# A change to a kernel

A Trainium2 kernel in raw Bass. Each change is traced through the code before it is run; then its result is given, and at the end why.

## The inputs

From the reference program:

~~~python
kernel_name = 'mk_gnn_resnorm_d4_gnn_r8_0f7d98'
~~~

The reference program's inputs, by name, type and shape:

~~~text
x: float32 [6250, 128]
src: int32 [100000]
dst: int32 [100000]
edge_type_8: int32 [100000]
edge_weight: float32 [100000]
node_type_8: int32 [6250]
L0_gnn_weights: float32 [4, 128, 128]
L1_gnn_w_comp_k: float32 [8, 4]
L1_gnn_w_basis_k: float32 [4, 16384]
L1_gnn_w_comp_q: float32 [8, 4]
L1_gnn_w_basis_q: float32 [4, 16384]
L1_gnn_w_comp_v: float32 [8, 4]
L1_gnn_w_basis_v: float32 [4, 16384]
L1_gnn_w_comp_a: float32 [8, 4]
L1_gnn_w_basis_a: float32 [4, 16384]
L1_gnn_relation_pri: float32 [8, 8]
L1_gnn_relation_att: float32 [8, 8, 16, 16]
L1_gnn_relation_msg: float32 [8, 8, 16, 16]
L1_gnn_loop_weight: float32 [128, 128]
L1_gnn_bias: float32 [128]
L2_gnn_W_l: float32 [128, 128]
L2_gnn_W_r: float32 [128, 128]
L2_gnn_att: float32 [4, 32]
L2_gnn_bias: float32 [128]
L3_gnn_Wq: float32 [128, 128]
L3_gnn_bq: float32 [128]
L3_gnn_Wk: float32 [128, 128]
L3_gnn_bk: float32 [128]
L3_gnn_Wv: float32 [128, 128]
L3_gnn_bv: float32 [128]
L3_gnn_Wo: float32 [128, 128]
L3_gnn_bo: float32 [128]
~~~

## The kernel

This version passes the check below. Parts that the changes do not touch are left out, as marked.

~~~python
from contextlib import ExitStack
import concourse.bass as bass
from concourse import mybir
ALU = mybir.AluOpType
ACT = mybir.ActivationFunctionType
AX = mybir.AxisListType
F32 = mybir.dt.float32
BF16 = mybir.dt.bfloat16
I32 = mybir.dt.int32
P = 128
N = 6250
E = 100000
D = 128
NBLK = -(-N // P)
NP = NBLK * P
TAIL = N - (NBLK - 1) * P
TYPES = 8
BASES = 4
G = 4
SLOTS = 4
EC = -(-E // (P * G * SLOTS)) * G * SLOTS
# ... lines 22 to 29 stand in the diff
TQ = 104
QT = CH // TQ
SPARE = SLOTS * G
BIG = 1.0e30
EPS = 1e-5
TINY = 1e-16
assert QT * TQ == CH and EC % (G * SLOTS) == 0
# ... lines 37 to 44 left out
def tools(nc, k, ctx, phase):
    def sb(name, shape, dt=F32):
        return ctx.enter_context(nc.sbuf_tensor(f"{phase}_{name}", shape, dt))
    def ps(name, shape, dt=F32):
        return ctx.enter_context(nc.psum_tensor(f"{phase}_{name}", shape, dt))
    def sem(name):
        semaphore = nc.alloc_semaphore(f"{phase}_{name}")
# ... lines 52 to 60 stand in the diff
    chunks, width = onehots.shape[1], onehots.shape[2]
    return nc.vector.tensor_tensor(
        onehots, count[:, 0:width].rearrange("p (a j) -> p a j", a=1).to_broadcast([P, chunks, width]),
        number.rearrange("p (g a) -> p g a", a=1).to_broadcast([P, chunks, width]), ALU.is_equal)
def in_rounds(engine, count, body):
    body(0, True)
    with engine.Fori(1, count) as i:
# ... lines 68 to 70 left out
        sb, ps, sem = tools(nc, k, ctx, "const")
        pool_step = sem("pool_step")
        made = sem("made")
        block = ctx.enter_context(nc.Block())
# ... lines 75 to 91 left out
def load_edges(nc, k, key, fields, rec, keys, prepare):
    with ExitStack() as ctx:
        sb, ps, sem = tools(nc, k, ctx, prepare)
# ... lines 95 to 101 left out
        block = ctx.enter_context(nc.Block())
        @block.sync
        def _(sp):
            sp.wait_ge(padded, 1)
            for n, field in enumerate([key, *fields]):
# ... lines 107 to 109 left out
                sp.dma_start(tile[0:rest, EMAIN:EMAIN + 1],
                             field[EMAIN * P:E].rearrange("(p c) -> p c", c=1)).then_inc(loaded, 16)
# ... lines 112 to 127 left out
def prefill(nc, k, tables, name):
    with ExitStack() as ctx:
        sb, ps, sem = tools(nc, k, ctx, name)
# ... lines 131 to 133 left out
        block = ctx.enter_context(nc.Block())
# ... lines 135 to 139 left out
        def _(sp):
            sp.wait_ge(filled, 1)
            for table in tables:
                sp.dma_start(table[LEAD:LEAD + NSLOT, :].rearrange("(p c) f -> p (c f)", p=P),
                             pad[:].rearrange("p c f -> p (c f)")).then_inc(stored, 16)
                sp.dma_start(table[0:LEAD, :], pad[0:1, 0, :]).then_inc(stored, 16)
            sp.wait_ge(stored, 32 * len(tables))
def histogram(nc, k, keys, counts, name):
    with ExitStack() as ctx:
        sb, ps, sem = tools(nc, k, ctx, name)
# ... lines 150 to 153 left out
        zero = sb("zero", [P, P], BF16)
        total = ps("total", [HIS, P])
        onehots = sem("onehots")
        summed = sem("summed")
        zeroed = sem("zeroed")
        block = ctx.enter_context(nc.Block())
        @block.vector
        def _(dve):
            nc.vector.memset(zero[:], 0.0).then_inc(zeroed, 1)
            with dve.Fori(0, steps) as i:
                for b in range(2):
                    dve.wait_ge(summed, i * 2 + b + 1)
                    here = bass.ds(i * 2 * batch + b * batch, batch)
                    mark(nc, oh_hi[:, b, :, :], k.count, keys[:, 0, here])
                    mark(nc, oh_lo[:, b, :, :], k.count, keys[:, 1, here]).then_inc(onehots, 1)
            dve.wait_ge(summed, 2 * steps + 2)
            nc.vector.tensor_copy(counts[:], total[:])
        @block.tensor
        def _(pe):
            pe.sem_inc(summed, 2)
            pe.wait_ge(zeroed, 1)
            nc.tensor.matmul(total[:], zero[:, 0:HIS], zero[:], start=True, stop=False, skip_group_check=True)
            with pe.Fori(0, steps) as i:
                for b in range(2):
# ... lines 178 to 181 left out
                    last.then_inc(summed, 1)
def place_blocks(nc, k, counts, first_place, o, name):
    with ExitStack() as ctx:
        sb, ps, sem = tools(nc, k, ctx, name)
        edges = sb("edges", [HIS, 1])
        edges_i = sb("edges_i", [HIS, 1], I32)
        chunks_i = sb("chunks_i", [HIS, 1], I32)
        chunks = sb("chunks", [HIS, 1])
# ... lines 190 to 195 left out
        block_f = sb("block_f", [P, CH])
# ... lines 197 to 203 left out
        block = ctx.enter_context(nc.Block())
# ... lines 205 to 209 left out
        def _(pe):
            nc.tensor.transpose(turned[:], k.before[:], k.ident[:]).then_inc(pe_step, 1)
            pe.wait_ge(d, 6)
            nc.tensor.matmul(starts[:], above[0:HIS, 0:HIS], chunks[:], start=True, stop=True).then_inc(pe_step, 1)
# ... lines 214 to 218 left out
        @block.vector
        def _(dve):
            nc.vector.memset(zeros[:], 0.0)
            nc.vector.tensor_reduce(edges[:], counts[:], AX.X, ALU.add).then_inc(d, 1)
            dve.wait_ge(d, 1)
            nc.vector.tensor_scalar(edges_i[:], edges[:], float(P - 1), None, ALU.add).then_inc(d, 1)
# ... lines 225 to 231 stand in the diff
            dve.wait_ge(pe_step, 2)
            nc.vector.tensor_copy(start[:], starts[:]).then_inc(d, 1)
            dve.wait_ge(numbered, 1)
            dve.wait_ge(d, 7)
            nc.vector.tensor_scalar(begun[:], chunk_no[:], start[:], None, ALU.is_ge).then_inc(d, 1)
            nc.vector.tensor_tensor(upto[:], upto[:], counts[:], ALU.subtract).then_inc(d, 1)
            nc.vector.tensor_scalar(start[:], start[:], float(P), float(LEAD), ALU.mult, ALU.add).then_inc(d, 1)
            dve.wait_ge(d, 10)
            nc.vector.tensor_scalar(first_place[:], upto[:], start[:], None, ALU.add)
            dve.wait_ge(pe_step, 3)
            nc.vector.tensor_scalar(block_f[:].rearrange("p (h c) -> p h c", h=2), begun_n[:, :, 0:half], -1.0,
# ... lines 243 to 248 stand in the diff
    with ExitStack() as ctx:
        sb, ps, sem = tools(nc, k, ctx, name)
        oh_hi = sb("oh_hi", [P, SLOTS, G, HIS], BF16)
        oh_lo = sb("oh_lo", [P, SLOTS, G, P], BF16)
        oh_hi_t = sb("oh_hi_t", [HIS, 2, G, P])
        next_sb = sb("next_sb", [HIS, 2, P])
# ... lines 255 to 257 left out
        earlier = sb("earlier", [P, 2, G])
        places = sb("places", [P, SLOTS, G], I32)
# ... lines 260 to 277 left out
        block = ctx.enter_context(nc.Block())
# ... lines 279 to 299 left out
        def _(pe):
# ... lines 301 to 305 left out
            nc.tensor.matmul(next_ps[:, 0:P], k.ident[0:HIS, 0:HIS], first_place[:], start=True, stop=False,
                             skip_group_check=True).then_inc(next_ready, 1)
            pe.wait_ge(onehots, 1)
            turn_onehots(0)
            with pe.Fori(0, groups // SLOTS) as i:
                for s in range(SLOTS):
# ... lines 312 to 315 left out
                    for g in range(G):
                        pe.wait_ge(next_copied, n * G + g + 1)
                        nc.tensor.matmul(next_ps[:, 0:P], oh_hi[:, s, g, :], oh_lo[:, s, g, :], start=False,
                                         stop=False, skip_group_check=True).then_inc(next_ready, 1)
# ... lines 320 to 330 left out
        def _(dve):
            def hot(n, s):
                here = bass.ds(n * G, G)
                mark(nc, oh_hi[:, s, :, :], k.count, keys[:, 0, here])
                mark(nc, oh_lo[:, s, :, :], k.count, keys[:, 1, here]).then_inc(onehots, 1)
# ... lines 336 to 374 left out
def read_order(nc, k, table, o, breaks, ints, floats, name):
    with ExitStack() as ctx:
        sb, ps, sem = tools(nc, k, ctx, name)
# ... lines 378 to 390 left out
        block = ctx.enter_context(nc.Block())
# ... lines 392 to 394 left out
        def _(sp):
            sp.dma_start(lst[:], chunk_major(LEAD)).then_inc(loaded, 16)
            sp.dma_start(prev[:], chunk_major(LEAD - 1)).then_inc(loaded, 16)
            sp.wait_ge(flagged, 2)
            sp.dma_start(breaks[0:NSLOT].rearrange("(q p e) -> p q e", q=QT, e=P), breaks_sb[:]).then_inc(stored, 16)
            sp.dma_start(breaks[NSLOT:NSLOT + P].rearrange("(a b) -> a b", a=1), end[:]).then_inc(stored, 16)
# ... lines 401 to 420 left out
        def _(dve):
# ... lines 422 to 428 left out
            for n, (f, out) in enumerate(fields + [(None, o.begins)]):
# ... lines 430 to 432 left out
                if n == 0:
                    base = o.block_base[:].rearrange("p (a c) -> p a c", a=QT // 4)
                    nc.vector.tensor_tensor(dst, src, base, ALU.subtract).then_inc(done, 1)
# ... lines 436 to 440 left out
def hop(nc, k, o, table_in, table_out, name, tally=None):
    with ExitStack() as ctx:
        sb, ps, sem = tools(nc, k, ctx, name)
        total = sb("total", [P, NBLK, D])
        odd = sb("odd", [P, NBLK, D])
# ... lines 446 to 448 left out
        sums = ps("sums", [P, 2, G, D])
# ... lines 450 to 452 left out
        summed = sem("summed")
        added = sem("added")
# ... lines 455 to 457 left out
        if tally is not None:
            tally_hi = sb("tally_hi", [P, 2, G, HIS], BF16)
            tally_lo = sb("tally_lo", [P, 2, G, P], BF16)
            zero = sb("zero", [P, P], BF16)
            tallies = ps("tallies", [HIS, P])
            zeroed = sem("zeroed")
            marked = sem("marked")
            tallied = sem("tallied")
        block = ctx.enter_context(nc.Block())
        @block.scalar
        def _(act):
            with act.Fori(0, ROUNDS) as i:
                for s in range(SLOTS):
                    act.wait_ge(summed, i * SLOTS + s + 1)
# ... lines 472 to 483 left out
        def _(pe):
            pe.sem_inc(summed, SLOTS)
            if tally is not None:
                pe.sem_inc(tallied, 2)
                pe.wait_ge(zeroed, 1)
                nc.tensor.matmul(tallies[:], zero[:, 0:HIS], zero[:], start=True, stop=False, skip_group_check=True)
            with pe.Fori(0, ROUNDS) as i:
                for s in range(SLOTS):
# ... lines 492 to 494 left out
                    pe.wait_ge(added, (i * SLOTS + s + 1) * G)
# ... lines 496 to 498 left out
                    last.then_inc(summed, 1)
# ... lines 500 to 506 left out
        def _(dve):
# ... lines 508 to 513 left out
            def add(n, b):
                blocks = load_blocks(nc, dve.engine, o.block[:, bass.ds(n * G, G)], G)
                dve.wait_ge(summed, n + SLOTS + 1)
                for g in range(G):
                    dve.wait_ge(added, n * G + g + 2 * G - 1)
                    here = (total, odd)[g % 2][:, bass.ds(blocks[g], 1), :]
                    nc.vector.tensor_tensor(here, here, sums[:, b, g:g + 1, :], ALU.add).then_inc(added, 1)
            dve.sem_inc(added, 2 * G - 1)
            nc.vector.memset(odd[:], 0.0)
            nc.vector.memset(total[:], 0.0).then_inc(added, 1)
            if tally is not None:
                nc.vector.memset(zero[:], 0.0).then_inc(zeroed, 1)
            def a_round(i, first):
                for s in range(SLOTS):
                    b = s % 2
                    n = i * SLOTS + s
                    dve.wait_ge(summed, n + 1)
                    weigh(n, s)
                    if tally is not None:
# ... lines 533 to 535 left out
                        mark(nc, tally_lo[:, b, :, :], k.count, tally[0][:, 1, group]).then_inc(marked, 1)
# ... lines 537 to 541 left out
            dve.wait_ge(added, GROUPS * G + 2 * G)
            nc.vector.tensor_tensor(total[:], total[:], odd[:], ALU.add).then_inc(joined, 1)
            if tally is not None:
                dve.wait_ge(tallied, GROUPS + 2)
# ... lines 546 to 551 left out
def segment_maximum(nc, k, o, breaks, heads, scores, minus, keep, name):
    strips = P // heads
    width = CH // strips
    length = width * P
    with ExitStack() as ctx:
        sb, ps, sem = tools(nc, k, ctx, name)
# ... lines 558 to 581 left out
        block = ctx.enter_context(nc.Block())
        @block.sync
        def _(sp):
            for s in range(strips):
                sp.dma_start(brk[s * heads:(s + 1) * heads, :],
                             breaks[s * length:(s + 1) * length + 1].rearrange("(a l) -> a l", a=1)
                             .to_broadcast([heads, length + 1])).then_inc(loaded, 16)
# ... lines 589 to 622 left out
        def _(dve):
# ... lines 624 to 629 left out
            dve.wait_ge(lined, width + 2)
            dve.wait_ge(loaded, 16 * strips)
            count = [0]
            def stepped(ins):
                count[0] += 1
                ins.then_inc(d, 1)
                dve.wait_ge(d, count[0])
            for step in range(2):
# ... lines 638 to 655 left out
                dve.wait_ge(d, count[0])
# ... lines 657 to 670 left out
            with dve.Fori(0, width // 2) as i:
                for b in range(2):
# ... lines 673 to 678 left out
                    for v in view[1:]:
                        here = v[:, :, c, :].rearrange("p s c h -> p s (c h)")
# ... lines 681 to 685 left out
NBD = NBLK + NBLK % 2
NPD = NBD * P
def score_pass(nc, k, o, index, table, row, head, values_at, store, spread, scores, extra, name):
    heads = D // head
    with ExitStack() as ctx:
        sb, ps, sem = tools(nc, k, ctx, name)
        rows = sb("rows", [P, SLOTS, G, row])
        ring = sb("ring", [P, SLOTS, G], I32)
        onehot = sb("onehot", [P, SLOTS, G, P], BF16)
        onehot_t = sb("onehot_t", [P, 2, G, P], BF16)
        pair = sb("pair", [P, 2, G, D])
# ... lines 697 to 699 left out
        chunks = own.shape[2]
# ... lines 701 to 712 left out
        block = ctx.enter_context(nc.Block())
# ... lines 714 to 745 left out
        def _(sp):
            if store is not None:
# ... lines 748 to 752 left out
                for s in range(SLOTS):
                    sp.wait_ge(kept[s], 16 * ROUNDS)
        @block.tensor
        def _(pe):
            pe.sem_inc(turned_ok, 1)
            pe.sem_inc(spread_ok, 2)
            with pe.Fori(0, ROUNDS) as i:
                for s in range(SLOTS):
                    n = i * SLOTS + s
                    b = s % 2
                    blocks = load_blocks(nc, pe.engine, o.block[:, bass.ds(n * G, G)], G)
# ... lines 764 to 778 left out
        def _(dve):
            def hot(n, s):
                mark(nc, onehot[:, s, :, :], k.count, o.place[:, bass.ds(n * G, G)]).then_inc(hot_ok, 1)
# ... lines 782 to 787 left out
            with dve.Fori(0, ROUNDS) as i:
                for s in range(SLOTS):
                    n = i * SLOTS + s
                    b = s % 2
                    here = bass.ds(n * G, G)
# ... lines 793 to 822 left out
            if extra:
                dve.wait_ge(scored, GROUPS + SLOTS)
                nc.vector.tensor_tensor(top[:, 0:CH, :], scores[:, 0:CH, :], self_score[:, 0:CH, :], ALU.max)
def exponentials(nc, k, tensors, begins, name):
    with ExitStack() as ctx:
        sb, ps, sem = tools(nc, k, ctx, name)
        raised = sem("raised")
        block = ctx.enter_context(nc.Block())
# ... lines 831 to 835 left out
        def _(dve):
            if begins is not None:
                dve.wait_ge(raised, len(tensors))
                t = tensors[-1]
                nc.vector.tensor_tensor(t[:], t[:], begins[:, 0:CH].rearrange("p (c a) -> p c a", a=1)
                                        .to_broadcast([P, CH, t[:].shape[2]]), ALU.mult)
def sum_pass(nc, k, o, store, weights, extras, total, name):
    extra_w = sum(t[:].shape[2] for t in extras)
    width = extra_w + (D if store is not None else 0)
    with ExitStack() as ctx:
# ... lines 846 to 860 stand in the diff
            def _(sp):
                with sp.Fori(0, ROUNDS) as i:
                    for s in range(SLOTS):
                        sp.wait_ge(weighed, i * SLOTS + s + 1)
                        sp.dma_start(values[:, s, :], store[bass.ds(i * SLOTS + s, 1), :, :]
                                     .rearrange("a p f -> p (a f)")).then_inc(loaded[s], 16)
        @block.scalar
        def _(act):
            with act.Fori(0, ROUNDS) as i:
                for s in range(SLOTS):
                    n = i * SLOTS + s
                    act.wait_ge(summed, n + 1)
                    at = width - extra_w
# ... lines 874 to 878 left out
        if store is not None:
            @block.gpsimd
            def _(pool):
                heads = weights[:].shape[2]
                pool.sem_inc(weighed, SLOTS)
                with pool.Fori(0, ROUNDS) as i:
                    for s in range(SLOTS):
                        pool.wait_ge(taken, i * SLOTS + s + 1)
                        pool.wait_ge(loaded[s], i * 16 + 16)
                        nc.gpsimd.tensor_tensor(
                            terms[:, s, :, 0:D].rearrange("p g (h f) -> p g h f", h=heads),
                            values[:, s, :].rearrange("p (g h f) -> p g h f", g=G, h=heads),
                            terms[:, s, :, D:D + heads].rearrange("p g (h a) -> p g h a", a=1)
                            .to_broadcast([P, G, heads, D // heads]), ALU.mult).then_inc(weighed, 1)
# ... lines 893 to 937 stand in the diff
    per_bank = 512 // room
    banks = -(-NBLK // per_bank)
    chunks = SLOTS * G
    assert 3 * width <= room
    with ExitStack() as ctx:
        sb, ps, sem = tools(nc, k, ctx, name)
        terms = sb("terms", [P, 2, chunks, 3, width], BF16)
        rest = sb("rest", [P, 2, chunks, width])
        onehot = sb("onehot", [P, SLOTS, G, P], BF16)
        zero = sb("zero", [P, 512], BF16)
        sums = ps("sums", [P, banks * per_bank, room])
        zeroed = sem("zeroed")
        hot = sem("hot")
        rounded = sem("rounded")
        left = sem("left")
        summed = sem("summed")
        block = ctx.enter_context(nc.Block())
# ... lines 955 to 967 left out
        def _(act):
            def split(r, b):
                act.wait_ge(summed, r * SLOTS + SLOTS)
# ... lines 971 to 973 left out
                for part in range(2):
                    act.wait_ge(left, r * 2 + (part + 1))
                    nc.scalar.copy(terms[:, b, :, part + 1, :], rest[:, b, :, :]).then_inc(rounded, 1)
# ... lines 977 to 979 left out
        def _(pe):
            def a_round(r, b, last):
                for s in range(SLOTS):
                    n = r * SLOTS + s
                    blocks = load_blocks(nc, pe.engine, o.block[:, bass.ds(n * G, G)], G)
                    pe.wait_ge(hot, n + 1)
                    pe.wait_ge(rounded, r * 3 + 3)
                    for g in range(G):
                        product = nc.tensor.matmul(sums[:, bass.ds(blocks[g], 1), 0:3 * width], onehot[:, s, g, :],
                                                   terms[:, b, s * G + g, :, :], start=False, stop=False,
                                                   skip_group_check=True)
                    product.then_inc(summed, 1)
            pe.sem_inc(summed, 2 * SLOTS)
            pe.wait_ge(zeroed, 1)
# ... lines 994 to 998 left out
        def _(dve):
            def leave(r, b, part):
                dve.wait_ge(rounded, r * 3 + (part + 1))
# ... lines 1002 to 1007 left out
                last.then_inc(left, 1)
            def a_round(r, b, last):
                for s in range(SLOTS):
                    n = r * SLOTS + s
                    dve.wait_ge(summed, n + SLOTS + 1)
                    mark(nc, onehot[:, s, :, :], k.count, o.place[:, bass.ds(n * G, G)]).then_inc(hot, 1)
                    if s % 2 == 0 and not last:
                        leave(r + 1, 1 - b, s // 2)
            nc.vector.memset(zero[:], 0.0).then_inc(zeroed, 1)
# ... lines 1017 to 1019 left out
            dve.wait_ge(summed, GROUPS + 2 * SLOTS)
            nc.vector.tensor_reduce(total[:], sums[:, 0:NBLK, 0:3 * width].rearrange("p b (a f) -> p b f a", a=3),
                                    AX.X, ALU.add)
def weigh_and_sum(nc, k, o, index, table, spread, total, name):
    heads = 8
    row = 2 * D + heads
    with ExitStack() as ctx:
        sb, ps, sem = tools(nc, k, ctx, name)
        rows = sb("rows", [P, SLOTS, G, row])
        ring = sb("ring", [P, SLOTS, G], I32)
        onehot = sb("onehot", [P, 2, G, P], BF16)
        onehot_f = sb("onehot_f", [P, 2, G, P])
        onehot_t = sb("onehot_t", [P, 2, G, P], BF16)
        pair = sb("pair", [P, 2, G, D])
        score = sb("score", [P, 2, G, heads])
        weight = sb("weight", [P, 2, G, heads])
        terms = sb("terms", [P, 2, G, D])
        turned = ps("turned", [P, 2, 2 * G, P], BF16)
        own = ps("own", [P, 2, G, D])
        sums = ps("sums", [P, 2, G, D])
# ... lines 1040 to 1050 left out
        summed = sem("summed")
        added = sem("added")
        d = sem("d")
        block = ctx.enter_context(nc.Block())
        @block.scalar
        def _(act):
# ... lines 1057 to 1063 left out
            def widen(n, b):
                act.wait_ge(summed, n + 1)
                nc.scalar.copy(onehot_f[:, b, :, :], onehot[:, b, :, :]).then_inc(widened, 1)
# ... lines 1067 to 1091 left out
        def _(pe):
            def spread_own(n, b):
                blocks = load_blocks(nc, pe.engine, o.block[:, bass.ds(n * G, G)], G)
# ... lines 1095 to 1109 left out
            pe.sem_inc(summed, 2)
            spread_own(0, 0)
            with pe.Fori(0, ROUNDS) as i:
                for s in range(SLOTS):
# ... lines 1114 to 1118 left out
                    pe.wait_ge(added, (n + 1) * G)
# ... lines 1120 to 1122 left out
                    last.then_inc(summed, 1)
        @block.vector
        def _(dve):
            def hot(n, b):
                mark(nc, onehot[:, b, :, :], k.count, o.place[:, bass.ds(n * G, G)]).then_inc(hot_ok, 1)
            def add(n, b, blocks, g):
                dve.wait_ge(added, n * G + g + 2 * G)
                here = total[:, bass.ds(blocks[g], 1), :]
                nc.vector.tensor_tensor(here, here, sums[:, b, g:g + 1, :], ALU.add).then_inc(added, 1)
            dve.sem_inc(added, 2 * G - 1)
            dve.sem_inc(weighed, SLOTS)
            nc.vector.memset(total[:], 0.0).then_inc(added, 1)
            hot(0, 0)
            def a_round(i, first):
                for s in range(SLOTS):
# ... lines 1138 to 1140 left out
                    if adding:
                        blocks = load_blocks(nc, dve.engine, o.block[:, bass.ds(n * G - 2 * G, G)], G)
# ... lines 1143 to 1151 left out
                    dve.wait_ge(summed, n + 1)
# ... lines 1153 to 1161 left out
                    nc.vector.tensor_tensor(score[:, b, :, :], score[:, b, :, :], rows[:, s, :, 2 * D:row],
                                            ALU.subtract).then_inc(d, 1)
# ... lines 1164 to 1171 left out
                    nc.vector.tensor_tensor(
# ... lines 1173 to 1175 left out
                        .to_broadcast([P, G, heads, D // heads]), ALU.mult).then_inc(weighed, 1)
            in_rounds(dve, ROUNDS, a_round)
            dve.wait_ge(summed, GROUPS + 2)
            for n in (GROUPS - 2, GROUPS - 1):
                blocks = load_blocks(nc, dve.engine, o.block[:, n * G:(n + 1) * G], G)
                for g in range(G):
                    add(n, n % 2, blocks, g)
HEADS1, HEADS2, HEADS3 = 8, 4, 8
PIECE = 10
PIECES = NBD // PIECE
assert PIECES * PIECE == NBD
BATCH = 5
BATCHES = NBD // BATCH
assert BATCHES * BATCH == NBD and BATCHES % 2 == 0
def in_steps(engine, step):
    count = [0]
    def take(instruction):
        count[0] += 1
        instruction.then_inc(step, 1)
        engine.wait_ge(step, count[0])
# ... lines 1196 to 1200 left out
        sb, ps, sem = tools(nc, k, ctx, name)
# ... lines 1202 to 1205 left out
        block = ctx.enter_context(nc.Block())
# ... lines 1207 to 1223 left out
        sb, ps, sem = tools(nc, k, ctx, name)
        loaded = sem("loaded")
        block = ctx.enter_context(nc.Block())
# ... lines 1227 to 1233 left out
def split_parts(nc, k, source, spread, at, name):
    width = source.shape[2]
    with ExitStack() as ctx:
        sb, ps, sem = tools(nc, k, ctx, name)
        rounded = sem("rounded")
        left = sem("left")
        pieces = [slice(n * PIECE, (n + 1) * PIECE) for n in range(PIECES)]
        block = ctx.enter_context(nc.Block())
# ... lines 1242 to 1258 left out
def layernorm(nc, k, x, out, name):
    with ExitStack() as ctx:
        sb, ps, sem = tools(nc, k, ctx, name)
# ... lines 1262 to 1268 left out
        summed = sem("summed")
# ... lines 1270 to 1273 left out
        block = ctx.enter_context(nc.Block())
        spread = lambda t, n: t[:, n * PIECE:(n + 1) * PIECE].rearrange("p (b a) -> p b a", a=1).to_broadcast([P, PIECE, D])
        @block.vector
        def _(dve):
            chain = in_steps(dve, step)
            dve.sem_inc(summed, 2)
            for n in range(PIECES):
                here = x[:, n * PIECE:(n + 1) * PIECE, :]
# ... lines 1282 to 1293 left out
            for n in range(PIECES):
                here = x[:, n * PIECE:(n + 1) * PIECE, :]
# ... lines 1296 to 1313 left out
def polynomial(nc, k, hops, weights, name):
    with ExitStack() as ctx:
        sb, ps, sem = tools(nc, k, ctx, name)
# ... lines 1317 to 1327 left out
        added = sem("added")
        block = ctx.enter_context(nc.Block())
# ... lines 1330 to 1384 left out
        def _(dve):
            dve.sem_inc(added, 2)
            with dve.Fori(0, BATCHES // 2) as i:
                for b in range(2):
                    n = i * 2 + b
                    dve.wait_ge(mixed, n * BATCH + BATCH + 2)
                    here = k.x[:, bass.ds(n * BATCH, BATCH), :]
# ... lines 1392 to 1394 left out
def type_weights(nc, k, node_type, comps, mix, name):
    with ExitStack() as ctx:
        sb, ps, sem = tools(nc, k, ctx, name)
# ... lines 1398 to 1401 left out
        part = sb("part", [P, 2, NBD, 4 * BASES])
# ... lines 1403 to 1406 left out
        block = ctx.enter_context(nc.Block())
# ... lines 1408 to 1418 left out
        def _(dve):
            chain = in_steps(dve, step)
# ... lines 1421 to 1434 left out
        sb, ps, sem = tools(nc, k, ctx, name)
# ... lines 1436 to 1438 left out
        block = ctx.enter_context(nc.Block())
# ... lines 1440 to 1464 left out
def relation_tables(nc, k, bases, att_sb, msg_sb, mix, queries, table, name):
    with ExitStack() as ctx:
        sb, ps, sem = tools(nc, k, ctx, name)
# ... lines 1468 to 1487 left out
        left = sem("left")
        right = sem("right")
        stored = [sem("stored0"), sem("stored1")]
        block = ctx.enter_context(nc.Block())
# ... lines 1492 to 1532 left out
        def _(pe):
# ... lines 1534 to 1542 left out
            def step(n, b, saved):
# ... lines 1544 to 1553 left out
                if not at(n, 0):
                    if not at(n, 1):
                        pe.wait_ge(left, n - 1)
# ... lines 1557 to 1569 left out
            pe.wait_ge(left, NBD - 1)
# ... lines 1571 to 1573 left out
        def _(dve):
# ... lines 1575 to 1579 left out
            def step(n, b, saved):
                for basis in range(BASES):
                    for j, out in enumerate((queries[:, bass.ds(n, 1), :], kv[:, 0:1, :], kv[:, 1:2, :])):
                        part = based[:, j:j + 1, basis, :]
# ... lines 1584 to 1600 left out
def relation_output(nc, k, total, base, loop_w, bias, mix, name):
    pairs = NBD // 2
    with ExitStack() as ctx:
        sb, ps, sem = tools(nc, k, ctx, name)
# ... lines 1605 to 1624 left out
        block = ctx.enter_context(nc.Block())
# ... lines 1626 to 1678 left out
        def _(dve):
            chain = in_steps(dve, step)
# ... lines 1681 to 1683 left out
            for n in range(NBLK):
                part = total[:, n, 0:D].rearrange("p (h f) -> p h f", h=HEADS1)
                over = total[:, n, D:D + HEADS1].rearrange("p (h a) -> p h a", a=1).to_broadcast([P, HEADS1, D // HEADS1])
                nc.vector.tensor_tensor(part, part, over, ALU.mult).then_inc(
# ... lines 1688 to 1691 left out
            def a_pair(n, b):
# ... lines 1693 to 1707 left out
                here = k.x[:, bass.ds(n * 2, 2), :]
# ... lines 1709 to 1714 left out
def project(nc, k, source, w, bias, outputs, name):
    width = w.shape[1]
    with ExitStack() as ctx:
        sb, ps, sem = tools(nc, k, ctx, name)
# ... lines 1719 to 1730 left out
        block = ctx.enter_context(nc.Block())
# ... lines 1732 to 1775 left out
        def _(dve):
            count = 0
            if bias is not None:
# ... lines 1779 to 1782 left out
                if count:
                    dve.wait_ge(scaled, count)
            dve.sem_inc(used, 2)
            with dve.Fori(0, BATCHES // 2) as i:
                for b in range(2):
# ... lines 1788 to 1791 left out
                    for lo, hi, scale, out, add in outputs:
                        here = out[:, bass.ds(n * BATCH, BATCH), :]
# ... lines 1794 to 1808 left out
def self_scores(nc, k, left, right, att_row, scores, name):
    with ExitStack() as ctx:
        sb, ps, sem = tools(nc, k, ctx, name)
        pair = sb("pair", [P, PIECE, D])
        step = sem("step")
        block = ctx.enter_context(nc.Block())
        @block.vector
        def _(dve):
            chain = in_steps(dve, step)
            for n in range(PIECES):
                here = slice(n * PIECE, (n + 1) * PIECE)
# ... lines 1820 to 1827 left out
def attention_output(nc, k, total, left_table, bias, name):
    with ExitStack() as ctx:
        sb, ps, sem = tools(nc, k, ctx, name)
        left = sb("left", [P, NBLK, D])
        bias_row = sb("bias_row", [P, D])
        den = sb("den", [P, NBLK, HEADS2])
        alone = sb("alone", [P, NBLK, HEADS2])
        loaded = sem("loaded")
        step = sem("step")
        block = ctx.enter_context(nc.Block())
        head = D // HEADS2
        @block.sync
        def _(sp):
            sp.dma_start(left[:], left_table[0:NP, :].rearrange("(b p) f -> p b f", p=P)).then_inc(loaded, 16)
            sp.dma_start(bias_row[:], row_on_all(bias)).then_inc(loaded, 16)
# ... lines 1843 to 1850 stand in the diff
            chain(nc.vector.tensor_single_scalar(den[:], den[:], TINY, ALU.max))
            chain(nc.vector.reciprocal(den[:], den[:]))
            dve.wait_ge(loaded, 32)
            for h in range(HEADS2):
# ... lines 1855 to 1861 stand in the diff
            chain(nc.vector.tensor_tensor(x, x, bias_row[:].rearrange("p (a f) -> p a f", a=1)
                                          .to_broadcast([P, NBLK, D]), ALU.add))
def value_rows(nc, k, total, values, table, name):
    with ExitStack() as ctx:
        sb, ps, sem = tools(nc, k, ctx, name)
        rows = sb("rows", [P, NBLK, D + HEADS3])
        rden = sb("rden", [P, NBLK, HEADS3])
# ... lines 1869 to 1871 left out
        block = ctx.enter_context(nc.Block())
        head = D // HEADS3
        @block.vector
        def _(dve):
            chain = in_steps(dve, step)
# ... lines 1877 to 1879 left out
            for h in range(HEADS3):
                f = slice(h * head, (h + 1) * head)
                nc.vector.tensor_tensor(rows[:, :, f], values[:, 0:NBLK, f],
                                        rden[:, :, h:h + 1].to_broadcast([P, NBLK, head]), ALU.mult).then_inc(made, 1)
# ... lines 1884 to 1888 left out
def load_nodes(nc, k, x, hops, name):
    with ExitStack() as ctx:
        sb, ps, sem = tools(nc, k, ctx, name)
# ... lines 1892 to 1894 left out
        block = ctx.enter_context(nc.Block())
# ... lines 1896 to 1899 left out
        def _(sp):
# ... lines 1901 to 1903 left out
            for h in range(3):
                sp.dma_start(hops[h][NP:NPD, :].rearrange("(b p) f -> p b f", p=P),
                             k.x[:, NBLK:NBD, :]).then_inc(loaded, 16)
# ... lines 1907 to 1909 left out
        sb, ps, sem = tools(nc, k, ctx, name)
        block = ctx.enter_context(nc.Block())
# ... lines 1912 to 1915 left out
def graph_network(nc, a, out):
    k = Shared()
    k.semaphores = []
    with ExitStack() as ctx:
        def sb(name, shape, dt=F32):
            return ctx.enter_context(nc.sbuf_tensor(f"k_{name}", shape, dt))
        def dram(name, shape, dt=F32):
            return nc.dram_tensor(name, shape, dt, kind="Internal").ap()
        k.ident = sb("ident", [P, P])
        k.identb = sb("identb", [P, P], BF16)
        k.before = sb("before", [P, P])
        k.count = sb("count", [P, P])
        k.countb = sb("countb", [P, P], BF16)
        k.ones = sb("ones", [P, P])
        k.x = sb("x", [P, NBD, D])
        mix = sb("mix", [P, NBD, 4 * BASES])
        by_src, by_dst = Order(), Order()
# ... lines 1933 to 1941 stand in the diff
        hops = [dram(f"hops{h}", [NPD, D]) for h in range(3)]
        related = dram("related", [TYPES, NPD, 2 * D])
        kept = dram("kept", [GROUPS, P, G * D])
        left_table = dram("left_table", [NPD, D])
        key_table = dram("key_table", [NPD, D])
        value_table = dram("value_table", [NPD, D])
        row_table = dram("row_table", [NPD, 2 * D + HEADS3])
# ... lines 1949 to 1951 left out
        prefill(nc, k, [by_src.sorted, by_dst.sorted], "prefill")
        def sort_edges(o, n, rec, keys, counts, ints, floats):
            with ExitStack() as sort:
                o.block_base = sort.enter_context(nc.sbuf_tensor(f"{n}_block_base", [P, CH], F32))
# ... lines 1956 to 1976 left out
        with ExitStack() as layer:
            scores = layer.enter_context(nc.sbuf_tensor("l1_scores", [P, CH, HEADS1], F32))
            with ExitStack() as first:
                spread = first.enter_context(nc.sbuf_tensor("l1_spread", [P, NBD, 3, D], BF16))
                with ExitStack() as dense:
                    def tmp(name, shape, dt=F32):
                        return dense.enter_context(nc.sbuf_tensor(f"l1_{name}", shape, dt))
# ... lines 1984 to 1987 left out
                                     a["L1_gnn_relation_pri"], att_sb, msg_sb, "l1_relations")
                    relation_tables(nc, k, [a[f"L1_gnn_w_basis_{p}"] for p in "qkv"], att_sb, msg_sb, mix, queries,
                                    related, "l1_tables")
                    split_parts(nc, k, queries[:], spread, 0, "l1_split")
                score_pass(nc, k, by_dst, by_dst.typed, related.rearrange("t n f -> (t n) f"), 2 * D, D // HEADS1, D,
                           kept, spread, scores, None, "l1_score")
# ... lines 1994 to 2000 stand in the diff
        layernorm(nc, k, k.x, None, "norm1")
        free_semaphores(nc, k)
        with ExitStack() as layer:
            scores = layer.enter_context(nc.sbuf_tensor("l2_scores", [P, CH, HEADS2], F32))
            loops = layer.enter_context(nc.sbuf_tensor("l2_loops", [P, CH, HEADS2], F32))
            with ExitStack() as first:
                def tmp(name, shape, dt=F32):
                    return first.enter_context(nc.sbuf_tensor(f"l2_{name}", shape, dt))
                top = tmp("top", [P, CH, HEADS2])
                att_row = tmp("att_row", [P, D])
                with ExitStack() as edges:
                    spread = edges.enter_context(nc.sbuf_tensor("l2_spread", [P, NBD, 3, D + HEADS2], BF16))
                    att_rows = edges.enter_context(nc.sbuf_tensor("l2_att_rows", [P, G * D], F32))
# ... lines 2014 to 2016 left out
                    with ExitStack() as dense:
                        w = dense.enter_context(nc.sbuf_tensor("l2_w", [P, 2 * D], F32))
                        right = dense.enter_context(nc.sbuf_tensor("l2_right", [P, NBD, D], F32))
                        left = dense.enter_context(nc.sbuf_tensor("l2_left", [P, NBD, D], F32))
                        loop_scores = dense.enter_context(nc.sbuf_tensor("l2_loop_scores", [P, NBD, HEADS2], F32))
                        turn_weights(nc, k, [(w[:, 0:D], a["L2_gnn_W_l"]), (w[:, D:2 * D], a["L2_gnn_W_r"])], "l2_turn")
                        project(nc, k, k.x, w[:], None, [(0, D, 1.0, left, False), (D, 2 * D, 1.0, right, False)],
                                "l2_project")
                        load_all(nc, k, [(left_table.rearrange("(b p) f -> p b f", p=P), left[:])], "l2_store")
                        self_scores(nc, k, left, right, att_row[:], loop_scores, "l2_self")
                        split_parts(nc, k, right[:], spread, 0, "l2_split")
                        split_parts(nc, k, loop_scores[:], spread, D, "l2_split_self")
                    score_pass(nc, k, by_dst, by_dst.other, left_table, D, D // HEADS2, 0, kept, spread, scores,
                               (att_rows, loops, top), "l2_score")
# ... lines 2031 to 2037 stand in the diff
        free_semaphores(nc, k)
        with ExitStack() as layer:
            with ExitStack() as softmax:
                scores = softmax.enter_context(nc.sbuf_tensor("l3_scores", [P, CH, HEADS3], F32))
                with ExitStack() as first:
                    spread = first.enter_context(nc.sbuf_tensor("l3_spread_q", [P, NBD, 3, D], BF16))
                    with ExitStack() as dense:
                        def tmp(name, shape, dt=F32):
                            return dense.enter_context(nc.sbuf_tensor(f"l3_{name}", shape, dt))
# ... lines 2047 to 2066 left out
                total = softmax.enter_context(nc.sbuf_tensor("l3_softmax_sums", [P, NBLK, 2 * HEADS3], F32))
# ... lines 2068 to 2072 left out
            total = layer.enter_context(nc.sbuf_tensor("l3_total", [P, NBD, D], F32))
# ... lines 2074 to 2102 left out
~~~

## The check

Each version is built for the chip and then run in the instruction-level simulator with its race detector on. The run must end, and the outputs must be finite and agree with the reference within bounds. A version can fail by a data race, a semaphore race, a deadlock, NaN or inf, wrong values, a read of memory that it has not written, or a refusal by the build. The simulator fills memory that was never written with NaN and refuses most reads of bytes that still belong to an earlier tile.

## Change 1, to the kernel above

~~~diff
--- before.py
+++ after.py
@@ -22,8 +22,10 @@
 PADS = EC * P - E
 EMAIN = E // P
 HIS = NBLK + 1
-CH = -(-((E + NBLK * (P - 1)) // P + -(-PADS // P)) // (G * SLOTS)) * G * SLOTS
+CH = -(-((E + NBLK * P - 1) // P) // (G * SLOTS)) * G * SLOTS
 NSLOT = CH * P
+BEHIND = -(-PADS // P) * P
+WINDOW = 2 * G
 LEAD = 1
 GROUPS = CH // G
 ROUNDS = GROUPS // SLOTS
@@ -52,9 +54,9 @@
         k.semaphores.append(semaphore)
         return semaphore
     return sb, ps, sem
-def load_blocks(nc, engine, chunk, count):
+def load_blocks(nc, engine, chunk, count, most=NBLK - 1):
     _, regs = nc.values_load_multi_w_load_instructions(
-        chunk, engines=[engine], min_val=0, max_val=NBLK - 1,
+        chunk, engines=[engine], min_val=0, max_val=most,
         skip_runtime_bounds_check_because="the table is clamped to the last block")
     return regs
 def mark(nc, onehots, count, number):
@@ -225,7 +227,7 @@
             dve.wait_ge(d, 2)
             nc.vector.tensor_single_scalar(chunks_i[:], edges_i[:], 7, ALU.arith_shift_right).then_inc(d, 1)
             dve.wait_ge(d, 3)
-            nc.vector.tensor_copy(chunks[:], chunks_i[:]).then_inc(d, 1)
+            nc.vector.tensor_single_scalar(chunks[:], chunks_i[:], 1, ALU.max).then_inc(d, 1)
             dve.wait_ge(pe_step, 1)
             nc.vector.tensor_copy(above[:], turned[:]).then_inc(d, 1)
             nc.vector.tensor_tensor_scan(upto[:], zeros[:], counts[:], 0.0, ALU.add, ALU.add).then_inc(d, 1)
@@ -243,6 +245,9 @@
                                     float(NBLK - 1), ALU.add, ALU.min).then_inc(d, 1)
             dve.wait_ge(d, 11)
             nc.vector.tensor_scalar(o.block_base[:], block_f[:], float(P), None, ALU.mult)
+            windows = block_f[32:33, :].rearrange("p (w c) -> p w c", c=WINDOW)
+            nc.vector.tensor_tensor(o.within[:, 0:CH].rearrange("p (w c) -> p w c", c=WINDOW), windows,
+                                    windows[:, :, 0:1].to_broadcast([1, CH // WINDOW, WINDOW]), ALU.subtract)
             nc.vector.memset(o.block[:, CH:], 0)
             nc.vector.tensor_copy(o.block[:, 0:CH], block_f[0:1, :])
 def scatter_edges(nc, k, rec, keys, first_place, table, name):
@@ -846,15 +851,16 @@
         sb, ps, sem = tools(nc, k, ctx, name)
         values = sb("values", [P, SLOTS, G * D]) if store is not None else None
         terms = sb("terms", [P, SLOTS, G, width])
-        odd = sb("odd", [P, total.shape[1], width])
+        zero = sb("zero", [P, 2 * width], BF16)
         onehot = sb("onehot", [P, SLOTS, G, P])
-        sums = ps("sums", [P, 2, 2, 512])
+        sums = ps("sums", [P, 2, WINDOW, 256])
         loaded = [sem(f"loaded{s}") for s in range(SLOTS)]
         hot = sem("hot")
         taken = sem("taken")
         weighed = sem("weighed")
         summed = sem("summed")
         added = sem("added")
+        zeroed = sem("zeroed")
         block = ctx.enter_context(nc.Block())
         if store is not None:
             @block.sync
@@ -893,45 +899,45 @@
         @block.tensor
         def _(pe):
             pe.sem_inc(summed, SLOTS)
+            pe.wait_ge(zeroed, 1)
             with pe.Fori(0, ROUNDS) as i:
                 for s in range(SLOTS):
                     n = i * SLOTS + s
-                    b = s % 2
+                    b = s // 2
+                    blocks = load_blocks(nc, pe.engine, o.within[:, bass.ds(n * G, G)], G, WINDOW - 1)
+                    if s % 2 == 0:
+                        pe.wait_ge(added, i * 2 + b + 2)
+                        for pair in range(WINDOW // 2):
+                            nc.tensor.matmul(sums[:, b, 2 * pair:2 * pair + 2, 0:width], zero[:, 0:P], zero[:],
+                                             start=True, stop=False, skip_group_check=True)
                     pe.wait_ge(hot, n + 1)
                     pe.wait_ge(taken, n + 1)
                     if store is not None:
                         pe.wait_ge(weighed, n + 1 + SLOTS)
-                    pe.wait_ge(added, (n + 1) * G)
                     for g in range(G):
-                        last = nc.tensor.matmul(sums[:, b, g // 2, (g % 2) * width:(g % 2 + 1) * width],
-                                                onehot[:, s, g, :], terms[:, s, g, :], start=True, stop=True)
+                        last = nc.tensor.matmul(sums[:, b, bass.ds(blocks[g], 1), 0:width], onehot[:, s, g, :],
+                                                terms[:, s, g, :], start=False, stop=False, skip_group_check=True)
                     last.then_inc(summed, 1)
         @block.vector
         def _(dve):
-            dve.sem_inc(added, 2 * G - 1)
-            nc.vector.memset(odd[:], 0.0)
-            nc.vector.memset(total[:], 0.0).then_inc(added, 1)
-            def add(n, b):
-                blocks = load_blocks(nc, dve.engine, o.block[:, bass.ds(n * G, G)], G)
-                dve.wait_ge(summed, n + SLOTS + 1)
-                for g in range(G):
-                    dve.wait_ge(added, n * G + g + 2 * G - 1)
-                    here = (total, odd)[g % 2][:, bass.ds(blocks[g], 1), :]
-                    part = sums[:, b, g // 2:g // 2 + 1, (g % 2) * width:(g % 2 + 1) * width]
-                    nc.vector.tensor_tensor(here, here, part, ALU.add).then_inc(added, 1)
+            def add(v, b):
+                first = load_blocks(nc, dve.engine, o.block[:, bass.ds(v * WINDOW, 1)], 1)
+                dve.wait_ge(summed, v * 2 + SLOTS + 2)
+                dve.wait_ge(added, v + 3)
+                here = total[:, bass.ds(first[0], WINDOW), :]
+                nc.vector.tensor_tensor(here, here, sums[:, b, :, 0:width], ALU.add).then_inc(added, 1)
             def a_round(i, first):
                 for s in range(SLOTS):
                     n = i * SLOTS + s
-                    b = s % 2
                     dve.wait_ge(summed, n + 1)
                     mark(nc, onehot[:, s, :, :], k.count, o.place[:, bass.ds(n * G, G)]).then_inc(hot, 1)
-                    if not (first and s < 2):
-                        add(n - 2, b)
+                    if s % 2 == 1 and not (first and s == 1):
+                        add(i * 2 + (s // 2 - 1), 1 - s // 2)
+            dve.sem_inc(added, 2)
+            nc.vector.memset(zero[:], 0.0).then_inc(zeroed, 1)
+            nc.vector.memset(total[:], 0.0).then_inc(added, 1)
             in_rounds(dve, ROUNDS, a_round)
-            for n in (GROUPS - 2, GROUPS - 1):
-                add(n, n % 2)
-            dve.wait_ge(added, GROUPS * G + 2 * G)
-            nc.vector.tensor_tensor(total[:], total[:], odd[:], ALU.add)
+            add(2 * ROUNDS - 1, 1)
 def small_sum_pass(nc, k, o, parts, total, name):
     width = total.shape[2]
     room = 64
@@ -1843,8 +1849,8 @@
         @block.vector
         def _(dve):
             chain = in_steps(dve, step)
-            edge_sum = total[:, :, D:D + HEADS2]
-            loop = total[:, :, D + HEADS2:D + 2 * HEADS2]
+            edge_sum = total[:, 0:NBLK, D:D + HEADS2]
+            loop = total[:, 0:NBLK, D + HEADS2:D + 2 * HEADS2]
             chain(nc.vector.tensor_single_scalar(alone[:], edge_sum, 0.0, ALU.is_equal))
             chain(nc.vector.tensor_tensor(loop, loop, alone[:], ALU.add))
             chain(nc.vector.tensor_tensor(den[:], edge_sum, loop, ALU.add))
@@ -1855,7 +1861,7 @@
                 f = slice(h * head, (h + 1) * head)
                 across = lambda t: t.to_broadcast([P, NBLK, head])
                 chain(nc.vector.tensor_tensor(left[:, :, f], left[:, :, f], across(loop[:, :, h:h + 1]), ALU.mult))
-                chain(nc.vector.tensor_tensor(left[:, :, f], left[:, :, f], total[:, :, f], ALU.add))
+                chain(nc.vector.tensor_tensor(left[:, :, f], left[:, :, f], total[:, 0:NBLK, f], ALU.add))
                 chain(nc.vector.tensor_tensor(left[:, :, f], left[:, :, f], across(den[:, :, h:h + 1]), ALU.mult))
             x = k.x[:, 0:NBLK, :]
             chain(nc.vector.tensor_tensor(x, x, left[:], ALU.add))
@@ -1933,9 +1939,10 @@
         for o, n in ((by_src, "src"), (by_dst, "dst")):
             o.place = sb(f"{n}_place", [P, CH + SPARE])
             o.begins = sb(f"{n}_begins", [P, CH])
-            o.block = sb(f"{n}_block", [1, CH + SPARE], I32)
+            by_chunk = sb(f"{n}_by_chunk", [33, CH + SPARE], I32)
+            o.block, o.within = by_chunk[0:1, :], by_chunk[32:33, :]
             o.other = sb(f"{n}_other", [P, CH + SPARE], I32)
-            o.sorted = dram(f"{n}_sorted", [LEAD + NSLOT, 4])
+            o.sorted = dram(f"{n}_sorted", [LEAD + NSLOT + BEHIND, 4])
             o.breaks = dram(f"{n}_breaks", [NSLOT + P], BF16)
         by_src.weight = sb("src_weight", [P, CH + SPARE])
         by_dst.typed = sb("dst_typed", [P, CH + SPARE], I32)
@@ -1994,7 +2001,7 @@
             segment_maximum(nc, k, by_dst, by_dst.breaks, HEADS1, scores, [scores], None, "l1_max")
             exponentials(nc, k, [scores], None, "l1_exp")
             with ExitStack() as second:
-                total = second.enter_context(nc.sbuf_tensor("l1_total", [P, NBD, D + HEADS1], F32))
+                total = second.enter_context(nc.sbuf_tensor("l1_total", [P, NBLK - 1 + WINDOW, D + HEADS1], F32))
                 sum_pass(nc, k, by_dst, kept, scores, [scores], total, "l1_sum")
                 relation_output(nc, k, total, a["L1_gnn_w_basis_a"], a["L1_gnn_loop_weight"], a["L1_gnn_bias"], mix,
                                 "l1_out")
@@ -2031,7 +2038,7 @@
                 segment_maximum(nc, k, by_dst, by_dst.breaks, HEADS2, top, [scores, loops], None, "l2_max")
             exponentials(nc, k, [scores, loops], by_dst.begins, "l2_exp")
             with ExitStack() as second:
-                total = second.enter_context(nc.sbuf_tensor("l2_total", [P, NBLK, D + 2 * HEADS2], F32))
+                total = second.enter_context(nc.sbuf_tensor("l2_total", [P, NBLK - 1 + WINDOW, D + 2 * HEADS2], F32))
                 sum_pass(nc, k, by_dst, kept, scores, [scores, loops], total, "l2_sum")
                 attention_output(nc, k, total, left_table, a["L2_gnn_bias"], "l2_out")
         layernorm(nc, k, k.x, None, "norm2")
~~~

### Trace

1. The diff, in order.
 - Constants: `CH` has a new formula; `BEHIND` and `WINDOW` are new.
 - `load_blocks`: gains a bound, `most`.
 - `place_blocks`: every block gets at least one chunk, and `o.within` is written on partition 32.
 - `sum_pass` allocations: `odd` goes; `zero` and `zeroed` come; `sums` becomes [P, 2, 8, 256].
 - PE: zero matmuls per window, then accumulating matmuls at a register offset.
 - DVE: one add per window of 8 chunks.
 - `attention_output`: `total` is sliced to NBLK.
 - Storage: `by_chunk` has 33 partitions, `o.sorted` grows by BEHIND rows, and both totals get NBLK - 1 + WINDOW blocks.

2. Constants. NBLK = 49, HIS = 50, EC = 784, PADS = 352. Old `CH`: 106223 // 128 = 829, plus 3 = 832, already a multiple of 16. New `CH`: 106271 // 128 = 830, rounded up to 832. So CH stays 832, GROUPS 208, ROUNDS 52, and `QT * TQ == CH` holds with QT = 8. WINDOW = 8 divides 832 into 104 windows.

3. Does the table hold every chunk now that empty blocks take one? A block with c edges takes at most (c + 127) / 128 chunks, or one if c = 0. The total is at most (E + 49*128 - 1) // 128 = 830, below 832. Pads start at chunk 830 at the latest and take 3 chunks, reaching 833. That is one chunk past NSLOT, and BEHIND = 384 extra rows hold it. `prefill` writes only `0:LEAD` and `LEAD:LEAD + NSLOT`, and the printed order loads start at LEAD and LEAD - 1. The scatter bound and `chunk_major` body are left out; the printed row counts are sufficient.

4. Can a window span more than 8 blocks? `tensor_single_scalar(chunks[:], chunks_i[:], 1, ALU.max)` makes consecutive starts differ by at least one, so the block number rises by at most one per chunk. It is clamped at 48 by `float(NBLK - 1), ALU.add, ALU.min`. Within eight chunks the difference from the first is 0 to 7, matching `WINDOW - 1`. The max takes int32 in and fp32 out; VectorE computes in fp32 and these values are small, so it is exact. Its `d` increment replaces the copy's, so the waits at 6, 7, 10 and 11 keep their counts.

5. Who writes `o.within`, and is the operand legal? `windows = block_f[32:33, :]` is read after `dve.wait_ge(d, 11)`, when block_f is complete. `block_f` is [P, CH] and feeds the all-partition `block_base`, so partition 32 must hold the same block numbers as partition 0. Both inputs and the output start at partition 32, so the different-quadrant hang described in the Trainium skill's VectorE page does not arise. The write covers columns 0..831. PE reads `bass.ds(n * G, G)` with n up to 207, ending at 831; the unwritten tail is never loaded. `o.block` stays on partition 0, including its memset tail. A row of `by_chunk` costs 848*4 bytes per partition, as before.

6. PSUM space and shape. `sums` is 2*8*256*4 = 16384 bytes, exactly eight banks. It is the only PSUM tensor in the fully printed allocation, and `tools` scopes PSUM by phase. Each of the eight window positions takes 1024 bytes, two per bank, four banks per b. Width is 128 + 8 = 136 in layer 1 and 128 + 4 + 4 = 136 in layer 2. The zero matmul writes 2 by 136 = 272 columns from `zero[:]` of 272, below 512 and inside one bank. Neither position crosses a bank.

7. Does accumulation start correctly? Four zero matmuls with start=True clear each bank's bits and set them on both 136-column parts, with values 0. The Trainium skill's PSUM page says start=True clears the whole bank's bits; one instruction covers both positions, so no second start in that bank undoes the first. Later matmuls have start=False and add. PSUM writes from matmuls land in issue order, per that page. Positions no chunk names hold 0, not stale data. Columns 136..255 are never read, since the add takes `0:width`.

8. Semaphores for reuse. DVE gives `added` 2, then 1 by the total memset, then 1 per add, so add(v) brings it to v + 4. PE waits for v + 2 before zeroing window v:
 - v = 0 needs 2, available from the initial increment and never from the memset alone.
 - v = 1 needs 3.
 - v = 2 needs 4, which is add(0) finished on buffer 0.
 - v = 103 needs 105, which is add(101) finished on buffer 1.
 
 DVE add(v) waits for `summed` at 2v + 6: the initial 4 plus groups through 2v + 1. For v = 0 that is 6, groups 0 and 1; for v = 103 it is 212, all 208 groups. It waits `added` at v + 3, the preceding add, or the memset for v = 0. The read-modify-write of overlapping total windows is ordered, and PE and DVE are on disjoint banks.

9. Indices of the adds. Round 0 does only s = 3, add(0, 0). Round 1: s = 1 gives add(1, 1), s = 3 gives add(2, 0). Round 51: add(101, 1) and add(102, 0). The tail does add(103, 1). Every window appears once with the parity PE used, b = s // 2.

10. Is there a cycle? In round i, DVE at s = 1 has marked through group 4i + 1 and waits for groups through 4i - 1. PE needs add(2i - 3) for that window, made one round earlier. At s = 3, DVE has marked 4i + 3 and waits through 4i + 1; PE needs add(2i - 2), made at s = 3 of round i - 1. The mark for n waits for group n - 4. At n = 4i + 2 that is group 4i - 2 in window 2i - 1, needing only add(2i - 3). `zeroed` is raised before any mark. The `taken` and `weighed` chains follow `summed`, not `added`, so no cycle appears.

11. Bounds of the total. `first` is at most 48 and 48 + 8 = 56 = NBLK - 1 + WINDOW. The memset covers all 56, and extra blocks receive only zero. `attention_output` slices to 49 wherever its own tensors are 49 long. `relation_output` prints per-block access with n < NBLK; its other reads of total are left out. The removed final join with `odd` also removed its wait, and nothing reads odd. The total grows by 3264 bytes in layer 1 and 3808 in layer 2, while odd's 27200 or 26656 bytes leave the sum phase.

12. Forecast. No fault is established. The riskiest new access is the windowed read of `sums` and read-modify-write of `total` beside PE's reuse. `dve.wait_ge(summed, v * 2 + SLOTS + 2)`, `dve.wait_ge(added, v + 3)` and `pe.wait_ge(added, i * 2 + b + 2)` close it. Residual doubt lies in the left-out uses of total and the register load from partition 32. The version is expected to pass.

Verdict before the run: it passes the check (chance of passing: 82 in 100).

### Result

The version passed the check.

## Why change 1 passed

A near version failed with a data race:

~~~text
PsumBankConflict: PSUM bank conflict (core 0): PE WRITE(l1_sum_sums) and the earlier DVE READ(l1_sum_sums) both use PSUM bank 0, partitions 0-31, and nothing orders them: the earlier instruction is DVE instruction #11520 and engine PE is only synchronized with DVE instructions through #11519.
Prior Instruction I-7451 : DVE TensorTensor out=[dt.float32@l1_total_set:R[DVE_tmp_7456][[7616, 128], [1, 1088]]] in=[dt.float32@l1_total_set:R[DVE_tmp_7456][[7616, 128], [1, 1088]], dt.float32@l1_sum_sums_set:[[4096, 128], [256, 8], [1, 136]]] op=AluOpType.add  update:S[l1_sum_added]++1
[cut]
~~~

From that version to this one:

~~~diff
--- before.py
+++ after.py
@@ -907,5 +907,5 @@
                     blocks = load_blocks(nc, pe.engine, o.within[:, bass.ds(n * G, G)], G, WINDOW - 1)
                     if s % 2 == 0:
-                        pe.wait_ge(added, i * 2 + b + 1)
+                        pe.wait_ge(added, i * 2 + b + 2)
                         for pair in range(WINDOW // 2):
                             nc.tensor.matmul(sums[:, b, 2 * pair:2 * pair + 2, 0:width], zero[:, 0:P], zero[:],
~~~

`sums` has two halves, so window v may be zeroed only after `add(v - 2)` has read that half. `added` starts at 2, the `total` memset makes it 3, and `add(v, b)` raises it to v + 4. `add(v - 2)` therefore brings it to v + 2, exactly what `pe.wait_ge(added, i * 2 + b + 2)` asks, since v = i * 2 + b.

The near version waits for v + 1, which `add(v - 3)` already gives. For v = 2 that is 3, reached by the memset alone, while the zero matmuls write the half that `add(0, 0)` reads. The message shows this kind of pair: a PE write to `l1_sum_sums` in bank 0, and the DVE add as instruction #11520 with PE synchronized only through #11519. PE zeroes before it waits on `hot`, so that wait does not cover it.

The rule comes from the message and from the PSUM page of the Trainium skill: a TensorE write and a VectorE read of one bank and quadrant must be ordered.

In the other direction, `dve.wait_ge(summed, v * 2 + SLOTS + 2)` holds each add until both groups have finished. The window fits because `tensor_single_scalar(chunks[:], chunks_i[:], 1, ALU.max)` makes the block number rise by at most one per chunk. The simulator pass says nothing certain about a chip.

The trace in hindsight. The forecast was right. Step 8 decided it: it recounted `added` as v + 4 after each add and matched PE's v + 2 to the add two windows earlier, the value the near run shows to be needed. Steps 6, 7 and 9 support it with eight banks, one zero matmul per bank and every window added once. Step 3 left the scatter bound and `chunk_major` unprinted, and step 11 left other reads of `total` in `relation_output`; the pass settles both for the test's inputs, together with the register load from partition 32 that step 12 doubted.

To carry over. When a double-buffered PSUM accumulator moves from one add per group to one per window, recount the reuse semaphore with its initial increments. A wait on `added` before zeroing window v must ask for at least the value left by the add of window v - 2, not v - 3.
